# Input staging moved from an eight-buffer ring to the per-image slots of z, with the waits that guarded the ring removed

A Trainium2 kernel in raw Bass, reviewed for correctness before it was run.

## The reference

~~~python
import numpy as np
import jax
import jax.numpy as jnp
def _softmax(x, axis=-1):
    return jax.nn.softmax(x, axis=axis)
def _gelu(x):
    return jax.nn.gelu(x, approximate=True)
def _silu(x):
    return jax.nn.silu(x)
def _sigmoid(x):
    return jax.nn.sigmoid(x)
def _layernorm(x, axis=-1, eps=1e-05):
    m = jnp.mean(x, axis=axis, keepdims=True)
    v = jnp.var(x, axis=axis, keepdims=True)
    return (x - m) / jnp.sqrt(v + eps)
def _scatter_add(tgt, idx, src, axis=0):
    return tgt.at[idx].add(src)
def _segment_sum(src, seg, n):
    return jax.ops.segment_sum(src, seg, n)
kernel_name = 'mk_conv_seq_d2_conv_nchw256_r2_99af2b'
def setup_inputs(seed: int=0):
    np.random.seed(seed)
    _w = jnp.asarray
    def _rec_inputs():
        import jax
        import jax.numpy as jnp
        _gk = jax.random.key(seed)
        x = -0.0003929 + 0.9999 * jax.random.normal(jax.random.fold_in(_gk, 1), (16, 128, 32, 32), jnp.float32)
        return x
    x = _rec_inputs()
    def _L0_conv_setup():
        import jax, jax.numpy as jnp
        from jax import lax
        import numpy as np
        S = 0.7071067811865476
        def dwt2(x):
            lo = (x[..., 0::2, :] + x[..., 1::2, :]) * S
            hi = (x[..., 0::2, :] - x[..., 1::2, :]) * S
            cA = (lo[..., 0::2] + lo[..., 1::2]) * S
            cV = (lo[..., 0::2] - lo[..., 1::2]) * S
            cH = (hi[..., 0::2] + hi[..., 1::2]) * S
            cD = (hi[..., 0::2] - hi[..., 1::2]) * S
            return (cA, cH, cV, cD)
        def _interleave(e, o, axis):
            s = jnp.stack([e, o], axis=axis)
            shp = list(e.shape)
            shp[axis] = shp[axis] * 2 if axis >= 0 else shp[axis] * 2
            out_shape = list(e.shape)
            out_shape[axis % e.ndim] *= 2
            return s.reshape(out_shape)
        def idwt2(cA, cH, cV, cD):
            lo_e = (cA + cV) * S
            lo_o = (cA - cV) * S
            lo = jnp.stack([lo_e, lo_o], axis=-1).reshape(cA.shape[:-1] + (cA.shape[-1] * 2,))
            hi_e = (cH + cD) * S
            hi_o = (cH - cD) * S
            hi = jnp.stack([hi_e, hi_o], axis=-1).reshape(cH.shape[:-1] + (cH.shape[-1] * 2,))
            r_e = (lo + hi) * S
            r_o = (lo - hi) * S
            B = lo.shape[:-2]
            H2, W = (lo.shape[-2], lo.shape[-1])
            x = jnp.stack([r_e, r_o], axis=-2).reshape(B + (2 * H2, W))
            return x
        def batchnorm_relu(x, gamma, beta, eps=1e-05):
            mean = jnp.mean(x, axis=(0, 2, 3), keepdims=True)
            var = jnp.var(x, axis=(0, 2, 3), keepdims=True)
            xn = (x - mean) * lax.rsqrt(var + eps)
            return jax.nn.relu(xn * gamma[None, :, None, None] + beta[None, :, None, None])
        key = jax.random.key(seed)
        ks = jax.random.split(key, 4)
        return {'x': jax.random.normal(ks[0], (16, 128, 32, 32), dtype=jnp.float32), 'conv_w': jax.random.normal(ks[1], (128, 128), dtype=jnp.float32) * 0.05, 'bn_gamma': jnp.ones((128,), jnp.float32), 'bn_beta': jnp.zeros((128,), jnp.float32), 'convW_w': jax.random.normal(ks[2], (128, 256, 3, 3), dtype=jnp.float32) * 0.02, 'convW_b': jnp.zeros((128,), jnp.float32), 'bnW_gamma': jnp.ones((128,), jnp.float32), 'bnW_beta': jnp.zeros((128,), jnp.float32)}
    _L0_conv_all = _L0_conv_setup()
    _L0_conv_in = {k: v for k, v in _L0_conv_all.items() if k in ('conv_w', 'bn_gamma', 'bn_beta', 'convW_w', 'convW_b', 'bnW_gamma', 'bnW_beta')}
    del _L0_conv_all
    def _L1_conv_setup():
        import jax, jax.numpy as jnp
        import numpy as np
        KSIZE = 3
        def median_blur(x, k):
            pad = (k - 1) // 2
            xp = jnp.pad(x, ((0, 0), (0, 0), (pad, pad), (pad, pad)))
            B, C, H, W = x.shape
            patches = jnp.stack([xp[:, :, i:i + H, j:j + W] for i in range(k) for j in range(k)], axis=-1)
            return jnp.median(patches, axis=-1)
        key = jax.random.key(seed)
        k1, k2, k3 = jax.random.split(key, 3)
        C = 128
        x = jax.random.normal(k1, (16, C, 32, 32), dtype=jnp.float32)
        W = jax.random.normal(k2, (C, C), dtype=jnp.float32) / jnp.sqrt(jnp.float32(C))
        b = jax.random.normal(k3, (C,), dtype=jnp.float32) * 0.01
        return {'x': x, 'W': W, 'b': b}
    _L1_conv_all = _L1_conv_setup()
    _L1_conv_in = {k: v for k, v in _L1_conv_all.items() if k in ('W', 'b')}
    del _L1_conv_all
    return {'x': x, 'L0_conv_conv_w': _L0_conv_in['conv_w'], 'L0_conv_bn_gamma': _L0_conv_in['bn_gamma'], 'L0_conv_bn_beta': _L0_conv_in['bn_beta'], 'L0_conv_convW_w': _L0_conv_in['convW_w'], 'L0_conv_convW_b': _L0_conv_in['convW_b'], 'L0_conv_bnW_gamma': _L0_conv_in['bnW_gamma'], 'L0_conv_bnW_beta': _L0_conv_in['bnW_beta'], 'L1_conv_W': _L1_conv_in['W'], 'L1_conv_b': _L1_conv_in['b']}
def reference(x, L0_conv_conv_w, L0_conv_bn_gamma, L0_conv_bn_beta, L0_conv_convW_w, L0_conv_convW_b, L0_conv_bnW_gamma, L0_conv_bnW_beta, L1_conv_W, L1_conv_b):
    import jax
    import jax.numpy as jnp
    def _L0_conv_ref(x, conv_w, bn_gamma, bn_beta, convW_w, convW_b, bnW_gamma, bnW_beta):
        import jax, jax.numpy as jnp
        from jax import lax
        import numpy as np
        S = 0.7071067811865476
        def dwt2(x):
            lo = (x[..., 0::2, :] + x[..., 1::2, :]) * S
            hi = (x[..., 0::2, :] - x[..., 1::2, :]) * S
            cA = (lo[..., 0::2] + lo[..., 1::2]) * S
            cV = (lo[..., 0::2] - lo[..., 1::2]) * S
            cH = (hi[..., 0::2] + hi[..., 1::2]) * S
            cD = (hi[..., 0::2] - hi[..., 1::2]) * S
            return (cA, cH, cV, cD)
        def _interleave(e, o, axis):
            s = jnp.stack([e, o], axis=axis)
            shp = list(e.shape)
            shp[axis] = shp[axis] * 2 if axis >= 0 else shp[axis] * 2
            out_shape = list(e.shape)
            out_shape[axis % e.ndim] *= 2
            return s.reshape(out_shape)
        def idwt2(cA, cH, cV, cD):
            lo_e = (cA + cV) * S
            lo_o = (cA - cV) * S
            lo = jnp.stack([lo_e, lo_o], axis=-1).reshape(cA.shape[:-1] + (cA.shape[-1] * 2,))
            hi_e = (cH + cD) * S
            hi_o = (cH - cD) * S
            hi = jnp.stack([hi_e, hi_o], axis=-1).reshape(cH.shape[:-1] + (cH.shape[-1] * 2,))
            r_e = (lo + hi) * S
            r_o = (lo - hi) * S
            B = lo.shape[:-2]
            H2, W = (lo.shape[-2], lo.shape[-1])
            x = jnp.stack([r_e, r_o], axis=-2).reshape(B + (2 * H2, W))
            return x
        def batchnorm_relu(x, gamma, beta, eps=1e-05):
            mean = jnp.mean(x, axis=(0, 2, 3), keepdims=True)
            var = jnp.var(x, axis=(0, 2, 3), keepdims=True)
            xn = (x - mean) * lax.rsqrt(var + eps)
            return jax.nn.relu(xn * gamma[None, :, None, None] + beta[None, :, None, None])
        cA, cH, cV, cD = dwt2(x)
        proc = lambda c: batchnorm_relu(jnp.einsum('bchw,oc->bohw', c, conv_w), bn_gamma, bn_beta)
        rimg0 = idwt2(proc(cA), proc(cH), proc(cV), proc(cD))
        a1, h1, v1, d1 = dwt2(x)
        a2, h2, v2, d2 = dwt2(a1)
        a3, h3, v3, d3 = dwt2(a2)
        r3 = idwt2(a3, h3, v3, d3)
        r2 = idwt2(r3, h2, v2, d2)
        rimg1 = idwt2(r2, h1, v1, d1)
        rimg = jnp.concatenate([rimg0, rimg1], axis=1)
        y = lax.conv_general_dilated(rimg, convW_w, window_strides=(1, 1), padding='SAME', dimension_numbers=('NCHW', 'OIHW', 'NCHW'))
        y = y + convW_b[None, :, None, None]
        return batchnorm_relu(y, bnW_gamma, bnW_beta)
    def _L1_conv_ref(x, W, b):
        import jax, jax.numpy as jnp
        import numpy as np
        KSIZE = 3
        def median_blur(x, k):
            pad = (k - 1) // 2
            xp = jnp.pad(x, ((0, 0), (0, 0), (pad, pad), (pad, pad)))
            B, C, H, W = x.shape
            patches = jnp.stack([xp[:, :, i:i + H, j:j + W] for i in range(k) for j in range(k)], axis=-1)
            return jnp.median(patches, axis=-1)
        x_denoised = median_blur(x, KSIZE)
        y = jnp.einsum('bchw,oc->bohw', x_denoised, W) + b[None, :, None, None]
        return x + y
    def _gn(v, G=32, eps=1e-05):
        B_, C_, H_, W_ = v.shape
        g = v.reshape(B_, G, C_ // G, H_, W_)
        m = jnp.mean(g, axis=(2, 3, 4), keepdims=True)
        s = jnp.var(g, axis=(2, 3, 4), keepdims=True)
        return ((g - m) / jnp.sqrt(s + eps)).reshape(v.shape)
    def _ln_c(v, eps=1e-06):
        m = jnp.mean(v, axis=1, keepdims=True)
        s = jnp.var(v, axis=1, keepdims=True)
        return (v - m) / jnp.sqrt(s + eps)
    def _ln_t(v, eps=1e-05):
        m = jnp.mean(v, axis=-1, keepdims=True)
        s = jnp.var(v, axis=-1, keepdims=True)
        return (v - m) / jnp.sqrt(s + eps)
    def _to_tokens(v):
        B_, C_, H_, W_ = v.shape
        return v.reshape(B_, C_, H_ * W_).transpose(0, 2, 1)
    def _from_tokens(t, like):
        B_, C_, H_, W_ = like.shape
        return t.transpose(0, 2, 1).reshape(B_, C_, H_, W_)
    x = _L0_conv_ref(x, L0_conv_conv_w, L0_conv_bn_gamma, L0_conv_bn_beta, L0_conv_convW_w, L0_conv_convW_b, L0_conv_bnW_gamma, L0_conv_bnW_beta)
    x = _L1_conv_ref(x, L1_conv_W, L1_conv_b)
    return x
_drawn_inputs = setup_inputs
def setup_inputs(seed=0):
    import zlib
    import numpy as np
    out = dict(_drawn_inputs(seed))
    spreads = {'L0_conv_bn_gamma': (1.0, 0.2),
     'L0_conv_bn_beta': (0.0, 0.1),
     'L0_conv_convW_b': (0.0, 0.8),
     'L0_conv_bnW_gamma': (1.0, 0.2),
     'L0_conv_bnW_beta': (0.0, 0.1)}
    factors = {'L1_conv_b': 4.446}
    for name, (base, spread) in spreads.items():
        noise = np.random.default_rng([zlib.crc32(name.encode()), seed]).standard_normal(out[name].shape)
        drawn = base * np.exp(spread * noise) if base else spread * noise
        out[name] = jnp.asarray(drawn.astype(out[name].dtype))
    for name, factor in factors.items():
        out[name] = (out[name] * factor).astype(out[name].dtype)
    return out
~~~

## The kernel before

This version passed the check below.

Parts that the change does not touch are left out, as marked.

~~~python
import concourse.bass as bass
from concourse import mybir
from contextlib import ExitStack
def wavelet_conv_median_kernel(nc, x, w1_t, w3_t, w2_t, vectors, out):
    fp32 = mybir.dt.float32
    ALU = mybir.AluOpType
    ACT = mybir.ActivationFunctionType
    IMAGES, CH, H, W = x.shape
    PIX = H * W
    HALF = PIX // 2
    BANDS = 4
    BAND = PIX // BANDS
    DIAG = BANDS - 1
    BANK = 512
    BH, BW = H // 2, W // 2
    KY = KX = 3
    PITCH = W + 1
    COLS = H * PITCH + 1
    ROWS = H + 1
    EPS = 1e-5
    LOW = -1.0e30
    PAIRS = IMAGES // 2
    R_HALF, X_HALF = 0, 1
    WARM_UP, KEEP_WARM = 8, 30
    RING = 8
    FILLS = {n: 1 for n in range(10, 16)}
    PRE = (4, 5)
    BY_DVE = (0, 2)
    BY_POOL = tuple(n for n in range(IMAGES) if n not in BY_DVE)
    SUMMED = (3, 6, 9, 12)
    OWN = [n for n in range(IMAGES) if n not in SUMMED]
    BN3_AT, FINISH_AT = 7, (16, 19, 22, 25, 28, 31, 34, 37, 40)
    HALVED = (0, 1, IMAGES - 2, IMAGES - 1)
    UNITS = [(n, row, rows) for n in range(IMAGES)
             for row, rows in (((0, H // 2), (H // 2, H // 2)) if n in HALVED else ((0, H),))]
    PARTS_ALL = 2 * len(UNITS)
    def last_unit(n):
        return max(u for u, unit in enumerate(UNITS) if unit[0] == n)
    x_img = x.rearrange("n c h w -> c n (h w)")
    out_img = out.rearrange("n c h w -> c n (h w)")
    ctx = ExitStack()
    with ctx:
        def sb(name, shape, dt=fp32):
            return ctx.enter_context(nc.sbuf_tensor(name, shape, dt))
        def sem(name):
            return ctx.enter_context(nc.semaphore(name))
        def at(ap, off, dims):
            return bass.AP(ap.tensor, ap.offset + off, [list(ap.ap[0])] + [list(d) for d in dims])
        y = sb("y", [CH, (IMAGES * ROWS + 1) * W])
        z = sb("z", [CH, IMAGES, PIX])
        raw = [sb(f"raw{k}", [CH, PIX]) for k in range(2)]
        xu03 = [sb(f"xu03_{k}", [CH, PIX]) for k in range(2)]
        ru12 = [sb(f"ru12_{k}", [CH, PIX]) for k in range(2)]
        ru03 = [sb(f"ru03_{k}", [CH, PIX]) for k in range(2)]
        ring = [raw[0], raw[1], ru03[0], ru03[1], ru12[1], ru12[0], xu03[1], xu03[0]]
        assert len(ring) == RING
        UP = BW + 1
        ODD = H * UP
        eo = sb("eo", [CH, 2 * H * UP + 1])
        wt = sb("wt", [CH, 2 * KY * KX * CH])
        v1 = sb("v1", [CH, 2 * KY * CH])
        w1 = sb("w1", [CH, CH])
        w2 = sb("w2", [CH, CH])
        unit = sb("unit", [CH, CH])
        p_kept = [sb(f"p_kept{k}", [CH, BANK]) for k in range(2)]
        sorted_cols = sb("sorted_cols", [CH, 3 * COLS])
        col_lo, col_mid, col_hi = (sorted_cols[:, k * COLS:(k + 1) * COLS] for k in range(3))
        odd_rows = [sorted_cols[:, k * HALF:(k + 1) * HALF] for k in range(2)]
        outer_taps = sorted_cols[:, PIX:PIX + 2 * KY * CH]
        unread = sorted_cols[:, PIX + 2 * KY * CH:PIX + 2 * KY * CH + PIX]
        vec = sb("vec", [CH, 6])
        g1, b1, cb3, g3, b3, cb2 = (vec[:, k:k + 1] for k in range(6))
        stats1 = sb("stats1", [CH, DIAG, PAIRS + 1, 6])
        diag_sum = sb("diag_sum", [CH, PAIRS + 1])
# ... lines 75 to 78 left out
        mv1 = sb("mv1", [CH, BANDS, 2])
        bn1 = sb("bn1", [CH, 6, BANDS])
        half_bn1 = sb("half_bn1", [CH, 2])
        y_sum = sb("y_sum", [CH, PARTS_ALL])
        y_sq = sb("y_sq", [CH, PARTS_ALL])
        neg_shift = sb("neg_shift", [CH, 1])
        sgn = sb("sgn", [CH, 1])
        zeros = sb("zeros", [CH, BANK], mybir.dt.bfloat16)
        abs_g3, neg_abs_g3, signed_b, beta_bias2 = (sb(n, [CH, 1]) for n in ("abs_g3", "neg_abs_g3", "signed_b", "beta_bias2"))
        y_total, sq_total, mean3, off3, neg_off3, sq_eps3, var3, sd3, r3, newton3, scale3, neg_scale3, shift3, shift3_bias2, mid3 = (
            sb(n, [CH, 1]) for n in ("y_total", "sq_total", "mean3", "off3", "neg_off3", "sq_eps3", "var3", "sd3", "r3",
                                     "newton3", "scale3", "neg_scale3", "shift3", "shift3_bias2", "mid3"))
        conv_ps = ctx.enter_context(nc.psum_tensor("conv_ps", [CH, 2, PIX], fp32))
        one_ps = ctx.enter_context(nc.psum_tensor("one_ps", [CH, 2, PIX], fp32))
        tmp1, tmp2 = one_ps[:, 0, :], one_ps[:, 1, :]
        x_in = [sem(f"x_in{k}") for k in range(RING)]
        raw_in = [sem(f"raw_in{k}") for k in range(2)]
        vec_in = sem("vec_in")
        w1_in = sem("w1_in")
        w2_in = sem("w2_in")
        w3_in = [sem(f"w3_in{k}") for k in range(2)]
        pads_set = sem("pads_set")
        w1_halved = sem("w1_halved")
        xu12_by_dve = sem("xu12_by_dve")
        xu12_by_pool = sem("xu12_by_pool")
        z_made = sem("z_made")
        odd_kept = sem("odd_kept")
        bands_made = sem("bands_made")
        diag_summed = sem("diag_summed")
        diag_shift_set = sem("diag_shift_set")
        dve_done = sem("dve_done")
# ... lines 110 to 156 left out
        def slot(n):
            first = n * (ROWS * W) + W
            return y[:, first:first + PIX]
        def zslot(n):
            return z[:, n, :]
        def even_rows(ap):
            return at(ap, 0, [[HALF, 2], [2 * BW, BH], [1, BW]])
        def other_rows(ap):
            return at(ap, BW, [[HALF, 2], [2 * BW, BH], [1, BW]])
        def wait_xu12(engine, n):
            if n in BY_DVE:
                engine.wait_ge(xu12_by_dve, BY_DVE.index(n) + 1)
            else:
                engine.wait_ge(xu12_by_pool, BY_POOL.index(n) + 1)
        def make_xu12(v, n):
            src = ring[n % RING]
            e, o = at(src[:, :], 0, [[2, HALF]]), at(src[:, :], 1, [[2, HALF]])
            v.tensor_tensor(slot(n)[:, 0:HALF], e, o, ALU.add)
            return v.tensor_tensor(slot(n)[:, HALF:PIX], e, o, ALU.subtract)
        def make_ru12(v, n):
            a_v = at(zslot(n), 0, [[HALF, 2], [BW, BH], [1, BW]])
            h_d = at(zslot(n), BAND, [[HALF, 2], [BW, BH], [1, BW]])
            v.tensor_tensor(even_rows(ru12[n % 2][:, :]), a_v, h_d, ALU.add)
            return v.tensor_tensor(other_rows(ru12[n % 2][:, :]), a_v, h_d, ALU.subtract)
        block = ctx.enter_context(nc.Block())
        @block.sync
        def _(sp):
            sp.dma_start(w1[:, :], w1_t).then_inc(w1_in, 16)
            w3_cols = w3_t.rearrange("c t o -> c (t o)")
            for n in range(RING):
                sp.dma_start(ring[n][:, :], x_img[:, n, :]).then_inc(x_in[n], 16)
            sp.dma_start(vec[:, :], vectors).then_inc(vec_in, 16)
            for half in (X_HALF, R_HALF):
                cols = slice(half * KY * KX * CH, (half + 1) * KY * KX * CH)
                sp.dma_start(wt[:, cols], w3_cols[:, cols]).then_inc(w3_in[half], 16)
            for n in range(RING, IMAGES):
                sp.wait_ge(x_in[n - RING], 16)
                wait_xu12(sp, n - RING)
                sp.dma_start(ring[n - RING][:, :], x_img[:, n, :]).then_inc(x_in[n - RING], 16)
            sp.dma_start(w2[:, :], w2_t).then_inc(w2_in, 16)
            for n in range(IMAGES):
                if n < 2:
                    sp.wait_ge(x_in[n], 32)
                    wait_xu12(sp, n + RING)
                else:
                    sp.wait_ge(raw_in[n % 2], 16 * (n // 2))
                    sp.wait_ge(xu03_made, n - 1)
                    sp.wait_ge(x_edges_made, n - 1)
                sp.dma_start(raw[n % 2][:, :], x_img[:, n, :]).then_inc(raw_in[n % 2], 16)
            for n in range(IMAGES - 1):
                if n in SUMMED:
                    sp.wait_ge(out_by_act, SUMMED.index(n) + 1)
                else:
                    sp.wait_ge(out_ready, OWN.index(n) + 1)
                sp.dma_start(out_img[:, n, :], slot(n)).then_inc(out_sent, 16)
            for part in range(2):
                sp.wait_ge(out_ready, len(OWN) + part)
                half = slice(part * HALF, (part + 1) * HALF)
                sp.dma_start(out_img[:, IMAGES - 1, half], slot(IMAGES - 1)[:, half]).then_inc(out_sent, 16)
            sp.wait_ge(out_sent, 16 * (IMAGES + 1))
        @block.gpsimd
        def _(pool):
            G = nc.gpsimd
            G.memset(at(y[:, :], 0, [[ROWS * W, IMAGES + 1], [1, W]]), LOW)
            G.memset(at(eo[:, :], BW, [[UP, H]]), 0.0)
            G.memset(at(eo[:, :], ODD, [[UP, H]]), 0.0).then_inc(pads_set, 1)
            def mix_taps(half, count):
                pool.wait_ge(w3_in[half], 16)
                row = [[KX * CH, KY], [1, CH]]
                left, mid, right = (at(wt[:, :], (half * KY * KX + kx) * CH, row) for kx in range(KX))
                dense = [[CH, KY], [1, CH]]
                outer = at(outer_taps, half * KY * CH, dense)
                G.tensor_tensor(outer, left, right, ALU.add).then_inc(outer_summed, 1)
                pool.wait_ge(outer_summed, count)
                G.tensor_tensor(at(v1[:, :], half * KY * CH, dense), mid, outer, ALU.add).then_inc(v1_mixed, 1)
                pool.wait_ge(v1_mixed, count)
                return G.tensor_tensor(mid, mid, outer, ALU.subtract)
            for n in BY_POOL:
                pool.wait_ge(x_in[n % RING], 16 * (n // RING + 1))
                make_xu12(G, n).then_inc(xu12_by_pool, 1)
                if n == 9:
                    mix_taps(X_HALF, 1).then_inc(x_taps_mixed, 1)
            mix_taps(R_HALF, 2).then_inc(taps_mixed, 1)
            def make_xu03(n):
                k = n % 2
                pool.wait_ge(raw_in[k], 16 * (n // 2 + 1))
                if n < 2:
                    wait_xu12(pool, IMAGES - 1 - n)
                else:
                    pool.wait_ge(y_done, 2 * (last_unit(n - 2) + 1))
                r = raw[k][:, :]
                G.tensor_tensor(at(xu03[k][:, :], 1, [[BW, H], [1, BW - 1]]), at(r, 1, [[W, H], [2, BW - 1]]),
                                at(r, 3, [[W, H], [2, BW - 1]]), ALU.subtract)
                G.tensor_tensor(at(xu03[k][:, :], HALF, [[BW, H], [1, BW - 1]]), at(r, 2, [[W, H], [2, BW - 1]]),
                                at(r, 0, [[W, H], [2, BW - 1]]), ALU.subtract).then_inc(xu03_made, 1)
            def make_ru03(n):
                k = n % 2
                pool.wait_ge(ru12_made, n + 1)
                u1, u2 = (at(ru12[k][:, :], off, [[BW, H], [1, BW]]) for off in (0, HALF))
                even = at(eo[:, :], 0, [[UP, H], [1, BW]])
                right = at(eo[:, :], 1, [[UP, H], [1, BW]])
                left = at(eo[:, :], ODD, [[UP, H], [1, BW]])
                odd = at(eo[:, :], ODD + 1, [[UP, H], [1, BW]])
                if n > 0:
                    pool.wait_ge(ru03_made, n)
                G.tensor_tensor(even, u1, u2, ALU.add)
                G.tensor_tensor(odd, u1, u2, ALU.subtract).then_inc(eo_made, 1)
                pool.wait_ge(eo_made, n + 1)
                if n < 2:
                    wait_xu12(pool, 2 + RING + n)
                else:
                    pool.wait_ge(rows_read, last_unit(n - 2) + 1)
                G.tensor_tensor(at(ru03[k][:, :], 0, [[BW, H], [1, BW]]), left, odd, ALU.subtract)
                G.tensor_tensor(at(ru03[k][:, :], HALF, [[BW, H], [1, BW]]), right, even, ALU.subtract).then_inc(ru03_made, 1)
            pool.wait_ge(pads_set, 1)
            for n in range(2):
                make_xu03(n)
            for n in range(2):
                make_ru03(n)
            for n in range(2, IMAGES):
                if n > 3:
                    pool.wait_ge(mids_read, last_unit(n - 3) + 1)
                pool.wait_ge(bands_normed, n + 1)
                pool.wait_ge(q_done, last_unit(n - 2) + 1)
                pool.wait_ge(ru03_made, n - 1)
                make_ru12(G, n).then_inc(ru12_made, 1)
                make_ru03(n)
                make_xu03(n)
            G.memset(unit[:, :], 1.0).then_inc(ones_set, 1)
            pool.wait_ge(ones_set, 1)
            G.affine_select(out=unit[:, :], in_=unit[:, :], pattern=[[-1, CH]], base=0, channel_multiplier=1,
                            compare_op=ALU.is_equal, fill=0.0).then_inc(unit_made, 1)
            def map_x1(n):
                G.tensor_scalar(slot(n), slot(n), scale3[:, :], shift3_bias2[:, :], ALU.mult, ALU.add).then_inc(x1_by_pool, 1)
            pool.wait_ge(bn3_ready, 1)
            for b in range(2):
                pool.wait_ge(half_normed, b + 1)
                G.memset(at(zslot(0), b * (H - 1) * W, [[W - 1, 2]]), 0.0).then_inc(half_ready, 1)
            map_x1(0)
            for n in range(1, IMAGES):
                pool.wait_ge(med_normed, n)
                G.memset(at(zslot(n), 0, [[(H - 1) * W, 2], [W - 1, 2]]), 0.0).then_inc(med_ready, 1)
                if n in OWN:
                    map_x1(n)
        @block.tensor
        def _(pe):
            def bank(u, b):
                return conv_ps[:, u % 2, b * BANK:(b + 1) * BANK]
            def through_w1(n):
# ... lines 306 to 311 left out
                mm.then_inc(z_made, 1)
            def taps(half, kx, ky):
                if kx is None:
                    return v1[:, (half * KY + ky) * CH:(half * KY + ky + 1) * CH]
                col = (half * KY * KX + ky * KX + kx) * CH
                return wt[:, col:col + CH]
            KY_ORDER = (1, 0, 2)
            def product(u, b, half, kx, plane, ky, start=False, stop=False, onto=False):
                n, row, rows = UNITS[u]
                dy = ky - 1
                r0, r1 = max(row, -dy), min(row + rows, H - dy)
                return nc.tensor.matmul(bank(u, b)[:, (r0 - row) * BW:(r1 - row) * BW], taps(half, kx, ky),
                                        plane[:, (r0 + dy) * BW:(r1 + dy) * BW], start=start, stop=stop, skip_group_check=onto)
            def planes(pair_of_planes):
                return pair_of_planes[:, 0:HALF], pair_of_planes[:, HALF:PIX]
            def pq_of_x(u, b, ky):
                plane = planes(slot(UNITS[u][0]))[b]
                product(u, b, X_HALF, (None, 1)[b], plane, ky, start=ky == KY_ORDER[0])
            def pq_of_r(u, b, done):
                plane = planes(ru12[UNITS[u][0] % 2][:, :])[b]
                onto = UNITS[u][0] in PRE
                for ky in KY_ORDER:
                    mm = product(u, b, R_HALF, (None, 1)[b], plane, ky, stop=ky == KY_ORDER[-1] and not onto, onto=onto)
                mm.then_inc(done, 1)
            def pq(u):
# ... lines 337 to 394 left out
            def mix(n, k):
                if n > 0:
                    pe.wait_ge(med_ready, n)
                for b in range(2):
# ... lines 399 to 402 left out
                    if n in SUMMED:
                        pe.wait_ge(x1_by_act, SUMMED.index(n) + 1)
                        mm = nc.tensor.matmul(conv_ps[:, k, half], unit[:, :], slot(n)[:, half], start=False, stop=True)
                    if b == 1 or n == IMAGES - 1:
                        mm.then_inc(mix_done, 1)
            other = len(UNITS) % 2
            pe.wait_ge(squares_summed, PARTS_ALL - 2)
            for _ in range(KEEP_WARM):
# ... lines 411 to 416 left out
            for n in range(2, IMAGES):
                if n - 2 in SUMMED:
                    pe.wait_ge(out_by_act, SUMMED.index(n - 2) + 1)
                else:
                    pe.wait_ge(out_ready, OWN.index(n - 2) + 1)
                mix(n, n % 2)
        @block.scalar
        def _(act):
            S = nc.scalar
            act.wait_ge(w1_in, 16)
            S.mul(w1[:, :], w1[:, :], 0.5).then_inc(w1_halved, 1)
            def keep_odd(n):
                act.wait_ge(z_made, n + 1)
                if n >= 2:
                    act.wait_ge(bands_made, n - 1)
                S.activation(at(odd_rows[n % 2], 0, [[BAND, 2], [BW, BH], [1, BW]]), other_rows(one_ps[:, n % 2, :]),
                             ACT.Identity).then_inc(odd_kept, 1)
            def diag_sums(src, shape, group, first=False):
                total, squares = (t[:, group:group + 1] for t in (diag_sum, diag_sq))
                if not first:
                    act.wait_ge(diag_summed, 2 * group)
                S.activation(at(unread, 0, shape), src, ACT.Identity, accum_out=total).then_inc(diag_summed, 1)
                if first:
                    act.wait_ge(diag_summed, 1)
                    S.mul(diag_neg_shift[:, :], total, -1.0 / (2 * BAND)).then_inc(diag_shift_set, 1)
                    act.wait_ge(diag_shift_set, 1)
                S.activation(at(unread, HALF, shape), src, ACT.Square, bias=diag_neg_shift[:, :], accum_out=squares).then_inc(diag_summed, 1)
            def pair_diag_sums(p):
                act.wait_ge(bands_made, 2 * p + 2)
                two = z[:, 2 * p:2 * p + 2, :].rearrange("c a q -> c (a q)")
                diag_sums(at(two, DIAG * BAND, [[PIX, 2], [1, BAND]]), [[BAND, 2], [1, BAND]], p, p == 0)
            for n in range(IMAGES):
                keep_odd(n)
                if n == min(FILLS) - 1:
                    act.wait_ge(x_taps_mixed, 1)
                    mid = at(wt[:, :], (X_HALF * KY * KX + 1) * CH, [[KX * CH, KY], [1, CH]])
                    S.mul(v1[:, X_HALF * KY * CH:2 * KY * CH], v1[:, X_HALF * KY * CH:2 * KY * CH], 0.5).then_inc(taps_halved, 1)
                    S.mul(mid, mid, 0.5).then_inc(taps_halved, 1)
                if n >= 3 and n % 2:
                    pair_diag_sums((n - 3) // 2)
            for i in range(2):
                n = IMAGES - 2 + i
                act.wait_ge(bands_made, n + 1)
                diag_sums(z[:, n, DIAG * BAND:PIX], [[1, BAND]], PAIRS - 1 + i)
            def norm_bands(n):
                for b in range(BANDS):
                    band = zslot(n)[:, b * BAND:(b + 1) * BAND]
                    ins = S.activation(band, band, ACT.Relu, bias=bn1[:, 5, b:b + 1], scale=bn1[:, 4, b:b + 1])
                    if n == 0 and b == 1:
                        ins.then_inc(first_pair_normed, 1)
                ins.then_inc(bands_normed, 1)
            def x_edges(n):
                k = n % 2
                act.wait_ge(raw_in[k], 16 * (n // 2 + 1))
                if n < 2:
                    wait_xu12(act, IMAGES - 1 - n)
                else:
                    act.wait_ge(y_done, 2 * (last_unit(n - 2) + 1))
                S.mul(at(xu03[k][:, :], 0, [[HALF + BW - 1, 2], [BW, H]]), at(raw[k][:, :], 1, [[W - 3, 2], [W, H]]),
                      -1.0).then_inc(x_edges_made, 1)
            act.wait_ge(var1_ready, 1)
            S.sqrt(bn1[:, 1, :], bn1[:, 0, :]).then_inc(sd1_ready, 1)
            for n in range(2):
                x_edges(n)
            act.wait_ge(bn1_ready, 1)
            for n in range(2):
                norm_bands(n)
            def keep_p(u):
                cols = UNITS[u][2] * BW
                act.wait_ge(p_done, u + 1)
                if u >= 2:
                    act.wait_ge(seeded, u - 1)
                S.activation(p_kept[u % 2][:, 0:cols], conv_ps[:, u % 2, 0:cols], ACT.Identity).then_inc(p_copied, 1)
            def keep_y(u, b):
                n, row, rows = UNITS[u]
                part, cols = 2 * u + b, rows * BW
                src = conv_ps[:, u % 2, b * BANK:b * BANK + cols]
                act.wait_ge(y_done, part + 1)
                S.activation(at(slot(n), row * W + b, [[2, cols]]), src, ACT.Identity, scale=sgn[:, :],
                             accum_out=y_sum[:, part:part + 1]).then_inc(y_kept, 1)
                if part == 0:
                    act.wait_ge(y_kept, 1)
                    S.mul(neg_shift[:, :], y_sum[:, 0:1], -1.0 / cols).then_inc(shift_set, 1)
                    act.wait_ge(shift_set, 1)
                S.activation(src, src, ACT.Square, bias=neg_shift[:, :], scale=sgn[:, :],
                             accum_out=y_sq[:, part:part + 1]).then_inc(squares_summed, 1)
            act.wait_ge(sgn_ready, 1)
            for u in range(2):
                keep_p(u)
            for i, n in enumerate(PRE):
                act.wait_ge(pre_done, i + 1)
                S.activation(slot(n), one_ps[:, i, :], ACT.Identity).then_inc(pre_kept, 1)
            norm_bands(2)
            def put_early(u, b):
                n = UNITS[u][0]
                act.wait_ge(pre_kept, PRE.index(n) + 1)
                act.wait_ge(squares_summed, 2 * (u - 2) + b + 1)
                S.activation(conv_ps[:, u % 2, b * BANK:(b + 1) * BANK], slot(n)[:, b * BANK:(b + 1) * BANK],
                             ACT.Identity).then_inc(pre_put, 1)
            for u in range(len(UNITS)):
                n, row, rows = UNITS[u]
                for b in range(2):
                    keep_y(u, b)
                    if u + 2 < len(UNITS) and UNITS[u + 2][0] in PRE:
                        put_early(u + 2, b)
                if u + 2 < len(UNITS):
                    keep_p(u + 2)
                if u == last_unit(n):
                    if n + 2 < IMAGES:
                        x_edges(n + 2)
                    if n + 3 < IMAGES:
                        norm_bands(n + 3)
            act.wait_ge(var3_ready, 1)
            S.sqrt(sd3[:, :], var3[:, :]).then_inc(sd3_ready, 1)
            act.wait_ge(bn3_ready, 1)
            act.wait_ge(med_made, 1)
            for b in range(2):
                half = z[:, 0, b * BANK:(b + 1) * BANK]
                S.activation(half, half, ACT.Relu, bias=shift3[:, :], scale=scale3[:, :]).then_inc(half_normed, 1)
            def norm_median(n):
                act.wait_ge(med_made, n + 1)
                S.activation(zslot(n), zslot(n), ACT.Relu, bias=shift3[:, :], scale=scale3[:, :]).then_inc(med_normed, 1)
            for n in range(1, IMAGES):
                norm_median(n)
                if n in SUMMED:
                    S.activation(slot(n), slot(n), ACT.Relu, bias=shift3[:, :], scale=scale3[:, :]).then_inc(x1_by_act, 1)
                if n - 2 in SUMMED:
                    act.wait_ge(mix_done, n - 1)
                    S.activation(slot(n - 2), conv_ps[:, n % 2, :], ACT.Identity, bias=cb2).then_inc(out_by_act, 1)
        @block.vector
        def _(dve):
            count = [0]
            def after(back=0):
                dve.wait_ge(dve_done, count[0] - back)
            def step(ins):
                count[0] += 1
                ins.then_inc(dve_done, 1)
            def chain(*args, op):
                step(op(*args))
                after()
            V = nc.vector
            V.memset(zeros[:, :], 0.0).then_inc(warm, 1)
            def split_x(n):
                dve.wait_ge(x_in[n % RING], 16 * (n // RING + 1))
                make_xu12(V, n).then_inc(xu12_by_dve, 1)
            def bands(n):
                dve.wait_ge(odd_kept, n + 1)
                even = even_rows(one_ps[:, n % 2, :])
                odd = at(odd_rows[n % 2], 0, [[BAND, 2], [BW, BH], [1, BW]])
                V.tensor_tensor(at(zslot(n), 0, [[HALF, 2], [BW, BH], [1, BW]]), even, odd, ALU.add)
                V.tensor_tensor(at(zslot(n), BAND, [[HALF, 2], [BW, BH], [1, BW]]), even, odd, ALU.subtract).then_inc(bands_made, 1)
            def pair_stats(p, b):
                dve.wait_ge(bands_made, 2 * p + 2)
                two = z[:, 2 * p:2 * p + 2, :].rearrange("c a q -> c (a q)")
                step(V.bn_stats(stats1[:, b, p, :], at(two, b * BAND, [[PIX, 2], [1, BAND]])))
            def image_stats(n, group):
                dve.wait_ge(bands_made, n + 1)
                for b in range(DIAG):
                    step(V.bn_stats(stats1[:, b, group, :], z[:, n, b * BAND:(b + 1) * BAND]))
            for n in BY_DVE:
                split_x(n)
            for n in range(IMAGES):
                bands(n)
                if n == 6:
                    dve.wait_ge(vec_in, 16)
                    chain(sgn[:, :], g3, 0.0, None, ALU.is_lt, op=V.tensor_scalar)
                    V.tensor_scalar(sgn[:, :], sgn[:, :], -2.0, 1.0, ALU.mult, ALU.add).then_inc(sgn_ready, 1)
# ... lines 584 to 596 left out
            N1 = IMAGES * BAND
            dve.wait_ge(diag_summed, 2 * (PAIRS + 1))
            step(V.reduce_sum(diag_total[:, :], diag_sum[:, :], axis=mybir.AxisListType.X))
            step(V.reduce_sum(diag_sq_total[:, :], diag_sq[:, :], axis=mybir.AxisListType.X))
# ... lines 601 to 612 left out
            var_eps, sd, rstd, t, scale1, shift1 = (bn1[:, k, :] for k in range(6))
            dve.wait_ge(var1_ready, 1)
            dve.wait_ge(sd1_ready, 1)
            chain(rstd, sd, op=V.reciprocal)
            step(V.tensor_tensor(t, rstd, rstd, ALU.mult))
            after()
            step(V.tensor_tensor(t, t, var_eps, ALU.mult))
            step(V.tensor_scalar(rstd, rstd, half_bn1[:, 0:1], None, ALU.mult))
            after(1)
            chain(t, t, -0.5, 1.5, ALU.mult, ALU.add, op=V.tensor_scalar)
            chain(scale1, rstd, t, ALU.mult, op=V.tensor_tensor)
            chain(t, mv1[:, :, 0], scale1, ALU.mult, op=V.tensor_tensor)
            V.tensor_scalar(shift1, t, -1.0, half_bn1[:, 1:2], ALU.mult, ALU.add).then_inc(bn1_ready, 1)
            dve.wait_ge(taps_mixed, 1)
            for t in (col_lo, col_mid, col_hi):
                step(V.memset(at(t, 0, [[PITCH, H + 1]]), LOW))
            for n in range(2):
                wait_xu12(dve, RING + 5 - n)
            for k, (normed, made) in enumerate(((first_pair_normed, first_sums_made), (bands_normed, ru12_made))):
                dve.wait_ge(normed, 1)
                upper, lower = (at(zslot(0), k * HALF + b * BAND, [[BW, BH], [1, BW]]) for b in range(2))
                rows = ru12[0][:, k * HALF:(k + 1) * HALF]
                V.tensor_tensor(at(rows, 0, [[2 * BW, BH], [1, BW]]), upper, lower, ALU.add)
                V.tensor_tensor(at(rows, BW, [[2 * BW, BH], [1, BW]]), upper, lower, ALU.subtract).then_inc(made, 1)
            dve.wait_ge(bands_normed, 2)
            make_ru12(V, 1).then_inc(ru12_made, 1)
            def seed_even(u):
                cols = UNITS[u][2] * BW
                p_bank, q_bank = (conv_ps[:, u % 2, b * BANK:b * BANK + cols] for b in range(2))
                dve.wait_ge(p_copied, u + 1)
                dve.wait_ge(q_done, u + 1)
                V.tensor_tensor(p_bank, p_kept[u % 2][:, 0:cols], q_bank, ALU.add)
            def seed_odd(u):
                cols = UNITS[u][2] * BW
                q_bank = conv_ps[:, u % 2, BANK:BANK + cols]
                V.tensor_tensor(q_bank, p_kept[u % 2][:, 0:cols], q_bank, ALU.subtract).then_inc(seeded, 1)
            def median(n, kept, pair0=0, pairs=BH, step=step, early=None, late=None):
                r0, nr = 2 * pair0, 2 * pairs
                first = n * (ROWS * W) + r0 * W
                top = y[:, first:first + (nr + 2) * W]
                dve.wait_ge(y_kept, kept)
                even = at(top, W, [[2 * W, pairs], [1, W]])
                odd = at(top, 2 * W, [[2 * W, pairs], [1, W]])
# ... lines 656 to 658 left out
                def twice(off):
                    return at(tmp1, off, [[W, pairs], [0, 2], [1, W]])
                def cols(t):
                    return at(t, r0 * PITCH + 1, [[2 * PITCH, pairs], [PITCH, 2], [1, W]])
                def highs():
                    return at(zslot(n), r0 * W, [[W, nr], [1, W]])
                step(V.tensor_tensor(sorted_rows(0), even, odd, ALU.min))
                V.tensor_tensor(sorted_rows(HALF), even, odd, ALU.max).then_inc(rows_read, 1)
                after()
                step(V.tensor_tensor(cols(col_mid), twice(0), third, ALU.max))
                if n > 0:
                    dve.wait_ge(med_made, n)
                step(V.tensor_tensor(cols(col_lo), twice(0), third, ALU.min))
                dve.wait_ge(rows_read, kept // 2)
                step(V.tensor_tensor(cols(col_hi), twice(HALF), third, ALU.max))
                after(2)
                step(V.tensor_tensor(cols(col_mid), twice(HALF), cols(col_mid), ALU.min))
                def pair(t, k):
                    return at(t, r0 * PITCH + 1 + k, [[PITCH, nr], [2, BW]])
# ... lines 678 to 685 left out
                p1 = at(tmp1, 0, [[BW, nr], [1, BW]])
                p2 = at(tmp1, HALF, [[BW, nr], [1, BW]])
                dense3 = at(tmp2, 0, [[W, nr], [2, BW], [1, 2]])
                dense = at(tmp2, 0, [[W, nr], [1, W]])
# ... lines 690 to 695 left out
                after(1)
                step(V.tensor_tensor(at(zslot(n), r0 * W, [[W, nr], [2, BW], [1, 2]]), both(HALF), outer(col_hi), ALU.min))
                after(1)
                step(V.tensor_tensor(p1, pair(col_mid, 0), pair(col_mid, 1), ALU.min))
# ... lines 700 to 705 left out
                step(V.tensor_tensor(body(col_lo), dense, highs(), ALU.min))
                dve.wait_ge(mids_read, kept // 2)
                step(V.tensor_tensor(padded(col_hi), both(HALF), outer(col_mid), ALU.min))
                after(1)
# ... lines 710 to 727 left out
            EARLY, LATE = {}, {}
# ... lines 729 to 741 left out
            for u in range(2):
                seed_even(u)
                seed_odd(u)
            dve.wait_ge(sgn_ready, 1)
            step(V.tensor_tensor(abs_g3[:, :], g3, sgn[:, :], ALU.mult))
            step(V.tensor_scalar(neg_abs_g3[:, :], g3, sgn[:, :], -1.0, ALU.mult, ALU.mult))
            step(V.tensor_tensor(signed_b[:, :], cb3, sgn[:, :], ALU.mult))
            step(V.tensor_tensor(beta_bias2[:, :], b3, cb2, ALU.add))
            dve.wait_ge(pads_set, 1)
            dve.wait_ge(pre_kept, len(PRE))
            medians(PIECES[:-3])
            def second_batch_norm():
                dve.wait_ge(squares_summed, PARTS_ALL)
                N = IMAGES * PIX
                step(V.reduce_sum(y_total[:, :], y_sum[:, :], axis=mybir.AxisListType.X))
# ... lines 757 to 766 left out
                chain(mid3[:, :], mean3[:, :], signed_b[:, :], signed_b[:, :], ALU.add, ALU.subtract, op=V.tensor_scalar)
                dve.wait_ge(sd3_ready, 1)
                chain(r3[:, :], sd3[:, :], op=V.reciprocal)
                dve.wait_ge(var3_ready, 1)
                chain(newton3[:, :], r3[:, :], r3[:, :], var3[:, :], ALU.mult, ALU.mult, op=V.scalar_tensor_tensor)
                chain(newton3[:, :], newton3[:, :], -0.5, 1.5, ALU.mult, ALU.add, op=V.tensor_scalar)
# ... lines 773 to 777 left out
            def finish(n, first=0, count=PIX, part=0):
                dve.wait_ge(x1_by_pool, OWN.index(n) + 1)
                dve.wait_ge(mix_done, n + 1 + part)
                v = slot(n)[:, first:first + count]
                V.scalar_tensor_tensor(v, v, cb2, conv_ps[:, n % 2, first:first + count], ALU.max, ALU.add).then_inc(out_ready, 1)
# ... lines 783 to 798 left out
def kernel(**inputs):
# ... lines 800 to 816 left out
    aps = [nc.dram_tensor(k, v.shape, mybir.dt.from_np(v.dtype), kind="ExternalInput").ap() for k, v in arrays.items()]
    shape = arrays["x"].shape
    out = nc.dram_tensor("out", shape, mybir.dt.float32, kind="ExternalOutput").ap()
# ... lines 820 to 823 left out
~~~

## The change

Each input image is loaded straight into its own slot of z, which is idle until the wavelet bands of that image are written there. The sixteen loads then need no ring, no buffer reuse and no stall of the load queue. `raw`, `xu03`, `ru12` and `ru03` are no longer borrowed as staging space, so the waits that kept their first real use behind the last staged image are dropped. Each image gets its own `x_in` semaphore.

~~~diff
--- before.py
+++ after.py
@@ -21,9 +21,8 @@
     LOW = -1.0e30
     PAIRS = IMAGES // 2
     R_HALF, X_HALF = 0, 1
     WARM_UP, KEEP_WARM = 8, 30
-    RING = 8
     FILLS = {n: 1 for n in range(10, 16)}
     PRE = (4, 5)
     BY_DVE = (0, 2)
     BY_POOL = tuple(n for n in range(IMAGES) if n not in BY_DVE)
@@ -51,10 +50,8 @@
         raw = [sb(f"raw{k}", [CH, PIX]) for k in range(2)]
         xu03 = [sb(f"xu03_{k}", [CH, PIX]) for k in range(2)]
         ru12 = [sb(f"ru12_{k}", [CH, PIX]) for k in range(2)]
         ru03 = [sb(f"ru03_{k}", [CH, PIX]) for k in range(2)]
-        ring = [raw[0], raw[1], ru03[0], ru03[1], ru12[1], ru12[0], xu03[1], xu03[0]]
-        assert len(ring) == RING
         UP = BW + 1
         ODD = H * UP
         eo = sb("eo", [CH, 2 * H * UP + 1])
         wt = sb("wt", [CH, 2 * KY * KX * CH])
@@ -90,9 +87,9 @@
                                      "newton3", "scale3", "neg_scale3", "shift3", "shift3_bias2", "mid3"))
         conv_ps = ctx.enter_context(nc.psum_tensor("conv_ps", [CH, 2, PIX], fp32))
         one_ps = ctx.enter_context(nc.psum_tensor("one_ps", [CH, 2, PIX], fp32))
         tmp1, tmp2 = one_ps[:, 0, :], one_ps[:, 1, :]
-        x_in = [sem(f"x_in{k}") for k in range(RING)]
+        x_in = [sem(f"x_in{n}") for n in range(IMAGES)]
         raw_in = [sem(f"raw_in{k}") for k in range(2)]
         vec_in = sem("vec_in")
         w1_in = sem("w1_in")
         w2_in = sem("w2_in")
@@ -168,10 +165,9 @@
                 engine.wait_ge(xu12_by_dve, BY_DVE.index(n) + 1)
             else:
                 engine.wait_ge(xu12_by_pool, BY_POOL.index(n) + 1)
         def make_xu12(v, n):
-            src = ring[n % RING]
-            e, o = at(src[:, :], 0, [[2, HALF]]), at(src[:, :], 1, [[2, HALF]])
+            e, o = at(zslot(n), 0, [[2, HALF]]), at(zslot(n), 1, [[2, HALF]])
             v.tensor_tensor(slot(n)[:, 0:HALF], e, o, ALU.add)
             return v.tensor_tensor(slot(n)[:, HALF:PIX], e, o, ALU.subtract)
         def make_ru12(v, n):
             a_v = at(zslot(n), 0, [[HALF, 2], [BW, BH], [1, BW]])
@@ -182,24 +178,18 @@
         @block.sync
         def _(sp):
             sp.dma_start(w1[:, :], w1_t).then_inc(w1_in, 16)
             w3_cols = w3_t.rearrange("c t o -> c (t o)")
-            for n in range(RING):
-                sp.dma_start(ring[n][:, :], x_img[:, n, :]).then_inc(x_in[n], 16)
-            sp.dma_start(vec[:, :], vectors).then_inc(vec_in, 16)
-            for half in (X_HALF, R_HALF):
-                cols = slice(half * KY * KX * CH, (half + 1) * KY * KX * CH)
-                sp.dma_start(wt[:, cols], w3_cols[:, cols]).then_inc(w3_in[half], 16)
-            for n in range(RING, IMAGES):
-                sp.wait_ge(x_in[n - RING], 16)
-                wait_xu12(sp, n - RING)
-                sp.dma_start(ring[n - RING][:, :], x_img[:, n, :]).then_inc(x_in[n - RING], 16)
+            for n in range(IMAGES):
+                sp.dma_start(zslot(n), x_img[:, n, :]).then_inc(x_in[n], 16)
+                if n == 7:
+                    sp.dma_start(vec[:, :], vectors).then_inc(vec_in, 16)
+                    for half in (X_HALF, R_HALF):
+                        cols = slice(half * KY * KX * CH, (half + 1) * KY * KX * CH)
+                        sp.dma_start(wt[:, cols], w3_cols[:, cols]).then_inc(w3_in[half], 16)
             sp.dma_start(w2[:, :], w2_t).then_inc(w2_in, 16)
             for n in range(IMAGES):
-                if n < 2:
-                    sp.wait_ge(x_in[n], 32)
-                    wait_xu12(sp, n + RING)
-                else:
+                if n >= 2:
                     sp.wait_ge(raw_in[n % 2], 16 * (n // 2))
                     sp.wait_ge(xu03_made, n - 1)
                     sp.wait_ge(x_edges_made, n - 1)
                 sp.dma_start(raw[n % 2][:, :], x_img[:, n, :]).then_inc(raw_in[n % 2], 16)
@@ -231,19 +221,17 @@
                 G.tensor_tensor(at(v1[:, :], half * KY * CH, dense), mid, outer, ALU.add).then_inc(v1_mixed, 1)
                 pool.wait_ge(v1_mixed, count)
                 return G.tensor_tensor(mid, mid, outer, ALU.subtract)
             for n in BY_POOL:
-                pool.wait_ge(x_in[n % RING], 16 * (n // RING + 1))
+                pool.wait_ge(x_in[n], 16)
                 make_xu12(G, n).then_inc(xu12_by_pool, 1)
                 if n == 9:
                     mix_taps(X_HALF, 1).then_inc(x_taps_mixed, 1)
             mix_taps(R_HALF, 2).then_inc(taps_mixed, 1)
             def make_xu03(n):
                 k = n % 2
                 pool.wait_ge(raw_in[k], 16 * (n // 2 + 1))
-                if n < 2:
-                    wait_xu12(pool, IMAGES - 1 - n)
-                else:
+                if n >= 2:
                     pool.wait_ge(y_done, 2 * (last_unit(n - 2) + 1))
                 r = raw[k][:, :]
                 G.tensor_tensor(at(xu03[k][:, :], 1, [[BW, H], [1, BW - 1]]), at(r, 1, [[W, H], [2, BW - 1]]),
                                 at(r, 3, [[W, H], [2, BW - 1]]), ALU.subtract)
@@ -261,11 +249,9 @@
                     pool.wait_ge(ru03_made, n)
                 G.tensor_tensor(even, u1, u2, ALU.add)
                 G.tensor_tensor(odd, u1, u2, ALU.subtract).then_inc(eo_made, 1)
                 pool.wait_ge(eo_made, n + 1)
-                if n < 2:
-                    wait_xu12(pool, 2 + RING + n)
-                else:
+                if n >= 2:
                     pool.wait_ge(rows_read, last_unit(n - 2) + 1)
                 G.tensor_tensor(at(ru03[k][:, :], 0, [[BW, H], [1, BW]]), left, odd, ALU.subtract)
                 G.tensor_tensor(at(ru03[k][:, :], HALF, [[BW, H], [1, BW]]), right, even, ALU.subtract).then_inc(ru03_made, 1)
             pool.wait_ge(pads_set, 1)
@@ -467,11 +453,9 @@
                 ins.then_inc(bands_normed, 1)
             def x_edges(n):
                 k = n % 2
                 act.wait_ge(raw_in[k], 16 * (n // 2 + 1))
-                if n < 2:
-                    wait_xu12(act, IMAGES - 1 - n)
-                else:
+                if n >= 2:
                     act.wait_ge(y_done, 2 * (last_unit(n - 2) + 1))
                 S.mul(at(xu03[k][:, :], 0, [[HALF + BW - 1, 2], [BW, H]]), at(raw[k][:, :], 1, [[W - 3, 2], [W, H]]),
                       -1.0).then_inc(x_edges_made, 1)
             act.wait_ge(var1_ready, 1)
@@ -556,9 +540,9 @@
                 after()
             V = nc.vector
             V.memset(zeros[:, :], 0.0).then_inc(warm, 1)
             def split_x(n):
-                dve.wait_ge(x_in[n % RING], 16 * (n // RING + 1))
+                dve.wait_ge(x_in[n], 16)
                 make_xu12(V, n).then_inc(xu12_by_dve, 1)
             def bands(n):
                 dve.wait_ge(odd_kept, n + 1)
                 even = even_rows(one_ps[:, n % 2, :])
@@ -625,10 +609,8 @@
             V.tensor_scalar(shift1, t, -1.0, half_bn1[:, 1:2], ALU.mult, ALU.add).then_inc(bn1_ready, 1)
             dve.wait_ge(taps_mixed, 1)
             for t in (col_lo, col_mid, col_hi):
                 step(V.memset(at(t, 0, [[PITCH, H + 1]]), LOW))
-            for n in range(2):
-                wait_xu12(dve, RING + 5 - n)
             for k, (normed, made) in enumerate(((first_pair_normed, first_sums_made), (bands_normed, ru12_made))):
                 dve.wait_ge(normed, 1)
                 upper, lower = (at(zslot(0), k * HALF + b * BAND, [[BW, BH], [1, BW]]) for b in range(2))
                 rows = ru12[0][:, k * HALF:(k + 1) * HALF]
~~~

## The check

The check is the build for the chip, then a run in the instruction-level simulator with its race detector on. The run must end, and the outputs must be finite and agree with the reference within bounds. The ways it can end:

A. it passes
B. a data race: two accesses to the same memory (SBUF, PSUM or DRAM) that nothing orders, a PSUM bank conflict among them
C. a semaphore race: a wait that different increments can meet, or an increment or clear that is not ordered with a wait and can change what the wait sees
D. deadlock or hang: instructions wait on each other for ever, whether the build finds the cycle, the simulator stops, or the run times out
E. NaN or inf turns up in an output or on the way
F. wrong values: finite, but they differ from the reference by more than the check allows
G. a read of memory that was never written or still holds another tile's data, or an access out of bounds
H. the build refuses the kernel: no space, an operand or instruction that the hardware rules do not allow, or a check of the builder such as low-precision accumulation
I. the chip stops the program with an error

## The review, before the run

**z slots, the new double use (largest risk).** `sp.dma_start(zslot(n), x_img[:, n, :])` writes slot n and `make_xu12` reads it. Later `bands(n)` on the Vector engine overwrites it.
- Load to read: `pool.wait_ge(x_in[n], 16)`, or `dve.wait_ge(x_in[n], 16)` for images 0 and 2.
- Read to overwrite: `make_xu12` ends in `xu12_by_pool` or `xu12_by_dve`. TensorE needs that before `through_w1(n)`, which reads both halves of `slot(n)` and raises `z_made`.
- `keep_odd(n)` then waits `z_made >= n + 1` and raises `odd_kept`. `bands(n)` waits `odd_kept >= n + 1`.
- The chain is Pool, TensorE, ScalarE, Vector for the same n. The passing version already relied on such transitive order: `bands` reads TensorE's `one_ps` behind `odd_kept` alone.
- The body of `through_w1` is not shown. It cannot produce `one_ps` correctly without waiting for xu12 of image n, and it did so before.
- The first `tensor_tensor` of `make_xu12` carries no increment. It is covered by the second on the same in-order engine, as it was when the ring was refilled.

**Other early users of z.** `diag_sums`, `pair_stats` and `image_stats` wait for `bands_made`. `norm_bands`, the median scratch and the border memsets come later. Loads of later slots overlap writes to earlier ones, but the byte ranges are disjoint, PIX elements apart.

**x_in counts.** There are sixteen semaphores, each incremented once by 16 and waited at 16. No wait can be met by mixed increments. Eight more semaphores stay below the 256 on the core, of which some are reserved, unless the hidden list is enormous.

**raw.** Images 0 and 1 load with no wait, because nothing else touches `raw` now. For n >= 2 the three waits remain: `raw_in` at 16·(n//2), `xu03_made` at n−1 and `x_edges_made` at n−1. For n=2 that is 16, 1, 1, which covers both readers of `raw[0]`.

**xu03.** Pool's `make_xu03` and ScalarE's `x_edges` are the first writers. Pool writes columns 1..15 of the first half and 0..14 of the second. ScalarE writes offset 0 and offset HALF+15 of every row. Together they fill all 1024 elements, so dropping the staged images exposes no unwritten byte. Reuse from n=2 keeps the `y_done` wait.

**ru12.** The Vector engine writes images 0 and 1 first, and even and odd rows cover the buffer. The deleted `wait_xu12(dve, RING+5-n)` protected only staged images 13 and 12. Pool's later `make_ru12` keeps its `q_done`, `mids_read` and `ru03_made` waits.

**ru03.** Two full halves are written by `make_ru03`. The `rows_read` wait for n >= 2 is kept.

**Side effects of the deleted waits.** Pool no longer waits for its own xu12 work. Its next accesses to `slot(n)` and `zslot(n)` come after `bands_normed`, `bn3_ready` or `med_normed`, which follow TensorE's use of xu12. ScalarE's later writes to `slot(n)` follow `y_done` or `pre_done`. The `sorted_cols` memsets still follow `taps_mixed`.

**Deadlock.** Apart from re-indexing `x_in`, only waits are removed. The weights are still queued after image 7, ahead of image 8, so `mix_taps` after image 9 gets them. SP issues all sixteen loads into `z` before its first blocking wait.

**Indices, space and numerics.** `at(zslot(n), 0, [[2, HALF]])` and offset 1 pick even and odd pixels, as in the ring. The DMA shapes are [CH, PIX] on both sides. No allocation grows, and the arithmetic is unchanged.

**Names.** Every visible use of `ring` and `RING` is gone. A hidden use would raise at build, but the omitted sections are mostly TensorE, statistics and median code, with no need of them.

The place deserving least trust is the reuse of `zslot(n)` between `make_xu12` and `bands(n)`, since no direct wait states it. The `z_made`/`odd_kept` chain closes it for each n.

A 93%, B 3%, C 0.5%, D 0.5%, E 0.5%, F 1%, G 0.5%, H 0.8%, I 0.2%.

Forecast: A.

## The result

The version passed the check. It also gave the right result on a Trainium2 chip.

## An earlier try

An earlier version of this change failed with a semaphore race:

~~~text
SemaphoreRace: DVE (I-1810) waits for semaphore $100 x_in >= 16, which can be met by SP (I-53) (incremented it to 16) and also by SP (I-60) (incremented it to 128): on hardware the wait may pass after either.
~~~

From that version to this one:

~~~diff
--- before.py
+++ after.py
@@ -82,19 +82,19 @@
         sgn = sb("sgn", [CH, 1])
         zeros = sb("zeros", [CH, BANK], mybir.dt.bfloat16)
         abs_g3, neg_abs_g3, signed_b, beta_bias2 = (sb(n, [CH, 1]) for n in ("abs_g3", "neg_abs_g3", "signed_b", "beta_bias2"))
         y_total, sq_total, mean3, off3, neg_off3, sq_eps3, var3, sd3, r3, newton3, scale3, neg_scale3, shift3, shift3_bias2, mid3 = (
             sb(n, [CH, 1]) for n in ("y_total", "sq_total", "mean3", "off3", "neg_off3", "sq_eps3", "var3", "sd3", "r3",
                                      "newton3", "scale3", "neg_scale3", "shift3", "shift3_bias2", "mid3"))
         conv_ps = ctx.enter_context(nc.psum_tensor("conv_ps", [CH, 2, PIX], fp32))
         one_ps = ctx.enter_context(nc.psum_tensor("one_ps", [CH, 2, PIX], fp32))
         tmp1, tmp2 = one_ps[:, 0, :], one_ps[:, 1, :]
-        x_in = sem("x_in")
+        x_in = [sem(f"x_in{n}") for n in range(IMAGES)]
         raw_in = [sem(f"raw_in{k}") for k in range(2)]
         vec_in = sem("vec_in")
         w1_in = sem("w1_in")
         w2_in = sem("w2_in")
         w3_in = [sem(f"w3_in{k}") for k in range(2)]
         pads_set = sem("pads_set")
         w1_halved = sem("w1_halved")
         xu12_by_dve = sem("xu12_by_dve")
         xu12_by_pool = sem("xu12_by_pool")
@@ -174,19 +174,19 @@
             h_d = at(zslot(n), BAND, [[HALF, 2], [BW, BH], [1, BW]])
             v.tensor_tensor(even_rows(ru12[n % 2][:, :]), a_v, h_d, ALU.add)
             return v.tensor_tensor(other_rows(ru12[n % 2][:, :]), a_v, h_d, ALU.subtract)
         block = ctx.enter_context(nc.Block())
         @block.sync
         def _(sp):
             sp.dma_start(w1[:, :], w1_t).then_inc(w1_in, 16)
             w3_cols = w3_t.rearrange("c t o -> c (t o)")
             for n in range(IMAGES):
-                sp.dma_start(zslot(n), x_img[:, n, :]).then_inc(x_in, 16)
+                sp.dma_start(zslot(n), x_img[:, n, :]).then_inc(x_in[n], 16)
                 if n == 7:
                     sp.dma_start(vec[:, :], vectors).then_inc(vec_in, 16)
                     for half in (X_HALF, R_HALF):
                         cols = slice(half * KY * KX * CH, (half + 1) * KY * KX * CH)
                         sp.dma_start(wt[:, cols], w3_cols[:, cols]).then_inc(w3_in[half], 16)
             sp.dma_start(w2[:, :], w2_t).then_inc(w2_in, 16)
             for n in range(IMAGES):
                 if n >= 2:
                     sp.wait_ge(raw_in[n % 2], 16 * (n // 2))
@@ -216,19 +216,19 @@
                 left, mid, right = (at(wt[:, :], (half * KY * KX + kx) * CH, row) for kx in range(KX))
                 dense = [[CH, KY], [1, CH]]
                 outer = at(outer_taps, half * KY * CH, dense)
                 G.tensor_tensor(outer, left, right, ALU.add).then_inc(outer_summed, 1)
                 pool.wait_ge(outer_summed, count)
                 G.tensor_tensor(at(v1[:, :], half * KY * CH, dense), mid, outer, ALU.add).then_inc(v1_mixed, 1)
                 pool.wait_ge(v1_mixed, count)
                 return G.tensor_tensor(mid, mid, outer, ALU.subtract)
             for n in BY_POOL:
-                pool.wait_ge(x_in, 16 * (n + 1))
+                pool.wait_ge(x_in[n], 16)
                 make_xu12(G, n).then_inc(xu12_by_pool, 1)
                 if n == 9:
                     mix_taps(X_HALF, 1).then_inc(x_taps_mixed, 1)
             mix_taps(R_HALF, 2).then_inc(taps_mixed, 1)
             def make_xu03(n):
                 k = n % 2
                 pool.wait_ge(raw_in[k], 16 * (n // 2 + 1))
                 if n >= 2:
                     pool.wait_ge(y_done, 2 * (last_unit(n - 2) + 1))
@@ -535,19 +535,19 @@
             def step(ins):
                 count[0] += 1
                 ins.then_inc(dve_done, 1)
             def chain(*args, op):
                 step(op(*args))
                 after()
             V = nc.vector
             V.memset(zeros[:, :], 0.0).then_inc(warm, 1)
             def split_x(n):
-                dve.wait_ge(x_in, 16 * (n + 1))
+                dve.wait_ge(x_in[n], 16)
                 make_xu12(V, n).then_inc(xu12_by_dve, 1)
             def bands(n):
                 dve.wait_ge(odd_kept, n + 1)
                 even = even_rows(one_ps[:, n % 2, :])
                 odd = at(odd_rows[n % 2], 0, [[BAND, 2], [BW, BH], [1, BW]])
                 V.tensor_tensor(at(zslot(n), 0, [[HALF, 2], [BW, BH], [1, BW]]), even, odd, ALU.add)
                 V.tensor_tensor(at(zslot(n), BAND, [[HALF, 2], [BW, BH], [1, BW]]), even, odd, ALU.subtract).then_inc(bands_made, 1)
             def pair_stats(p, b):
                 dve.wait_ge(bands_made, 2 * p + 2)
~~~

## Why

**Load completion.** This place is decided by a run. In the earlier try all sixteen loads incremented one `x_in`, and image n was awaited with `wait_ge(x_in, 16 * (n + 1))`. SP issues the loads with no wait between them, so all can be in flight together.

The tool refused the wait for 16. That is the Vector engine's wait for image 0, since image 2, its only other one, waits for 48. The increment to 16 can meet it, and so can the increment to 128, which is the eighth increment of 16. The numbers I-53 and I-60 fit the first and eighth load, issued one after the other before `vec`. A count on a shared semaphore does not say which load supplied it. The Trainium skill's "DMA: Bandwidth & Descriptors" page gives the mechanism: a DMA's increments come from engines that finish independently, so two DMAs in flight that are awaited one by one need a semaphore each.

The passing version has `x_in = [sem(f"x_in{n}") for n in range(IMAGES)]`. Each is incremented once by 16 and awaited at 16, so only image n's own load can meet the wait. The diff from the earlier try touches only this declaration, the increment and the two waits. The staging in `z` and the removed waits are the same in both versions.

**Why the ring could share.** The old ring used each semaphore twice, but SP ran `sp.wait_ge(x_in[n - RING], 16)` and `wait_xu12(sp, n - RING)` before the second load. The first load had landed and been read before the second could count. `raw_in` still works that way, through `raw_in`, `xu03_made` and `x_edges_made`. `out_sent` is shared by 17 stores, but its only wait in the code shown is for the full 272.

**Reuse of the z slots.** The load is the first writer of slot n, so it needs no wait. `make_xu12` reads it behind `x_in[n]`. `bands(n)` overwrites it behind `dve.wait_ge(odd_kept, n + 1)`; `odd_kept` follows `act.wait_ge(z_made, n + 1)`, and `z_made` comes from `through_w1(n)` on TensorE. The rest of the body of `through_w1` is left out, so its wait on xu12 cannot be quoted; the race detector accepted the chain as a whole. If `odd_kept` ran one image early, `bands` could overwrite pixels that `make_xu12` had not yet read (not run).

**Buffers no longer borrowed.** `raw`, `xu03`, `ru12` and `ru03` used to hold staged images before their real use. The removed `wait_xu12` calls protected those images only. The waits for n >= 2 remain because they protect real reuse.

Removing the staging also removes old finite bytes, so the first real writes must cover everything that is read. In `xu03`, Pool writes columns 1 to 15 of each row in the first half and 0 to 14 in the second; ScalarE writes column 0 of the first and 15 of the second. `ru12` gets even and odd rows, and `ru03` gets two full halves. An omitted edge column would now be an unwritten read, where a staged image formerly lay (not run).

**Queue order.** The weights still leave after image 7, so `mix_taps` after image 9 is not blocked. SP meets no wait before all sixteen loads are issued.

**Not settled.** No run tests the z chain or any single removed wait in isolation, and no timing is shown.

## On a chip

The simulated run shows one timing of the sixteen loads, while the Trainium skill's "DMA: Bandwidth & Descriptors" page says a DMA's engines finish independently, so the order of arrival on a chip may differ. With one semaphore per image that order should not matter, by the code. The chip run shown gave the right result, which tries the timings of that run only.

## The review in hindsight

The forecast of A was right. The step that decided it is the count: "There are sixteen semaphores, each incremented once by 16 and waited at 16. No wait can be met by mixed increments." That is exactly the property the earlier try lacked and was refused for.

The review also checked that the first writes of `xu03` cover all 1024 elements, which matters because the staged images no longer fill the buffer beforehand. It called the z reuse the least trusted place and traced it through `z_made` and `odd_kept`, saying openly that the body of `through_w1` was not visible.

One small slip: it gives the chain as "Pool, TensorE, ScalarE, Vector". For images 0 and 2 the first link is the Vector engine itself, through `xu12_by_dve`. The conclusion is unaffected.

## What to carry to other kernels

When loads that were throttled by buffer reuse are all issued at once, check their completion semaphores again. A running count on one shared semaphore does not identify which load landed; give each load in flight its own, or wait only for the full total. Where one semaphore serves several loads with a wait for each, check that each later load is issued only after the earlier one is known to have landed and, where it reuses the same buffer, its readers have finished, as with `raw_in` here.
